# A change to a kernel

A Trainium2 kernel in Tile for eight cores. Each change is traced through the code before it is run; then its result is given, and at the end why.

## The inputs

From the reference program:

~~~python
kernel_name = 'mk_conv_seq_d1_conv_nhwc256_f00ea6'
~~~

The reference program's inputs, by name, type and shape, before any split over the cores:

~~~text
x: bfloat16 [16, 64, 64, 256]
L0_conv_qkv_w: bfloat16 [256, 768]
L0_conv_qkv_b: bfloat16 [768]
L0_conv_proj_w: bfloat16 [256, 256]
L0_conv_proj_b: bfloat16 [256]
L0_conv_n1_w: bfloat16 [256]
L0_conv_n1_b: bfloat16 [256]
L0_conv_n2_w: bfloat16 [256]
L0_conv_n2_b: bfloat16 [256]
L0_conv_mlp_w1: bfloat16 [256, 512]
L0_conv_mlp_b1: bfloat16 [512]
L0_conv_mlp_w2: bfloat16 [512, 256]
L0_conv_mlp_b2: bfloat16 [256]
~~~

## The kernel

This version passes the check below.

~~~python
import math
import ml_dtypes
import numpy as np
import concourse.bass as bass
import concourse.tile as tile
from concourse import mybir
from concourse.libnrt import ArmIdentity
from concourse.kernels.custom_comms.operand import get_peer_info
BF = mybir.dt.bfloat16
F32 = mybir.dt.float32
U16 = mybir.dt.uint16
ACT = mybir.ActivationFunctionType
ALU = mybir.AluOpType
POOL = mybir.EngineType.Pool
SP = mybir.EngineType.SP
NARM = 512
Q0 = [0, 9, 18, 27, 36, 45, 54]
QN = [9, 9, 9, 9, 9, 9, 10]
K0 = [0, 8, 17, 26, 35, 44, 53]
STYPE = [0, 1, 1, 1, 1, 1, 2]
SCALE = 32 ** -0.5
BIG = -30000.0
LIFT = 24.0
def input_shard_spec():
    return {"x": (("core_a", "core_b", "hbm"), None, None, None)}
def _rel(s, i):
    return min(max(i - 1, 0), 61) - K0[s]
def _runs(s):
    step = 3 if QN[s] == 9 else 2
    return [list(range(b, b + step)) for b in range(0, 6, step)] + [[6]]
def _mask_tables():
    left = np.zeros((128, 128), np.float32)
    for r in range(9):
        for a in range(11):
            for b in range(11):
                if not (r <= a <= r + 2):
                    left[r, a * 11 + b] = BIG
                if not (r <= b <= r + 2):
                    left[9 + r, a * 11 + b] = BIG
    left[18] = LIFT / SCALE
    offs = {}
    cols = []
    o = 0
    for ty, s in ((0, 0), (1, 1), (2, 6)):
        for blocks in _runs(s):
            offs[(ty, blocks[0])] = o
            for i in range(Q0[s], Q0[s] + QN[s]):
                for blk, j in [(b, j) for b in blocks for j in range(Q0[b], Q0[b] + QN[b])]:
                    v = np.zeros(32, np.float32)
                    v[_rel(s, i)] = 1.0
                    v[9 + _rel(blk, j)] = 1.0
                    v[18] = 1.0
                    cols.append(v)
                    o += 1
    right = np.stack(cols, axis=1)
    l4 = np.zeros((128, 128), np.float32)
    r4 = np.zeros((128, o), np.float32)
    for g in range(4):
        l4[32 * g:32 * g + 32] = left[:32]
        r4[32 * g:32 * g + 32] = right
    return l4, r4, offs, o
def kernel(tc, ins, outs):
    nc = tc.nc
    I = {k.replace("L0_conv_", ""): v for k, v in ins.items()}
    x2d = I["x"].rearrange("b h w c -> (b h w) c")
    out2d = outs[0].rearrange("b h w c -> (b h w) c")
    l4, r4, moffs, mtot = _mask_tables()
    l4_d = nc.inline_tensor(l4.astype(ml_dtypes.bfloat16), name="mask_left")
    r4_d = nc.inline_tensor(r4.astype(ml_dtypes.bfloat16), name="mask_right")
    eye_d = nc.inline_tensor(np.eye(128, dtype=np.float32), name="eye128")
    log2pa = {}
    for k in range(NARM):
        a = ArmIdentity(k, n=NARM)
        log2pa[(a.node_id_4, a.logical)] = a.pa
    from contextlib import ExitStack
    es = ExitStack()
    with es:
        sb = lambda name, bufs: es.enter_context(tc.sbuf_pool(name=name, bufs=bufs))
        order = ExitStack()
        order.enter_context(tc.manual_schedule(engines={mybir.EngineType.Activation, mybir.EngineType.PE}))
        cp = sb("const", 1)
        xp = sb("xp", 16)
        hp = sb("hp", 1)
        h1p = sb("h1p", 3)
        h2p = sb("h2p", 4)
        qkp = sb("qkp", 2)
        vp = sb("vp", 2)
        dp = es.enter_context(tc.tile_pool(name="dp", bufs=1, space=bass.MemoryType.DRAM))
        pp = sb("pp", 2)
        rp = sb("rp", 2)
        tp = sb("tp", 2)
        up = sb("up", 3)
        gp = sb("gp", 3)
        op = sb("op", 2)
        mp = sb("mp", 1)
        sp = sb("sp", 2)
        psS = es.enter_context(tc.psum_pool(name="psS", bufs=1))
        psO = es.enter_context(tc.psum_pool(name="psO", bufs=1))
        psW = es.enter_context(tc.psum_pool(name="psW", bufs=3))
        xT = [[xp.tile([128, 2, 512], BF, name=f"xT{i}_{j}", tag="xT") for j in range(8)] for i in range(2)]
        def load(img):
            for j in range(8):
                nc.sync.dma_start_transpose(xT[img][j][:], x2d[img * 4096 + j * 512: img * 4096 + (j + 1) * 512, :])
        def const(shape, dt, name):
            return cp.tile(shape, dt, name=name)
        wqkv_raw = gp.tile([128, 2, 768], BF, name="wqkv_raw", tag="G")
        w1_raw = gp.tile([128, 2, 512], BF, name="w1_raw", tag="G")
        wp_raw = gp.tile([128, 2, 256], BF, name="wp_raw", tag="G")
        wqkv = const([128, 2, 768], BF, "wqkv")
        wp = const([128, 2, 256], BF, "wp")
        w1 = const([128, 2, 512], BF, "w1")
        w2 = const([128, 4, 256], BF, "w2")
        vecs = const([128, 18], BF, "vecs")
        vecf = const([128, 18], F32, "vecf")
        b1c = const([128, 4], BF, "b1c")
        stats = const([128, 32], F32, "stats")
        nstat = [0]
        def stat():
            nstat[0] += 1
            return {"accum_out": stats[:, nstat[0] - 1:nstat[0]]} if nstat[0] <= 32 else {}
        b2b = const([128, 2, 256], BF, "b2b")
        ident = const([128, 128], BF, "ident")
        ml = const([128, 128], BF, "ml")
        mr = const([128, mtot], BF, "mr")
        ones = const([128, 32], BF, "ones")
        qkb = const([128, 2], F32, "qkb")
        pbe = const([128, 2], F32, "pbe")
        b1e = const([128, 4], F32, "b1e")
        vbb = const([128, 2], BF, "vbb")
        SET = "natural_log_exp_and_others"
        def load(img, js):
            for j in js:
                nc.sync.dma_start_transpose(xT[img][j][:], x2d[img * 4096 + j * 512: img * 4096 + (j + 1) * 512, :])
        nc.scalar.preload_act_table_set(SET)
        with nc.allow_non_contiguous_dma("small vectors"):
            vec = lambda nm, c, n, q: q.dma_start(vecs[:, c:c + n], I[nm].rearrange("(m p) -> p m", p=128))
            load(0, range(2))
            vec("n1_w", 0, 2, nc.scalar)
            nc.sync.dma_start(wqkv_raw[:], I["qkv_w"].rearrange("(k p) m -> p k m", p=128))
            vec("n1_b", 2, 2, nc.scalar)
            vec("qkv_b", 8, 6, nc.scalar)
            load(0, range(2, 4))
            nc.sync.dma_start(ml[:], l4_d[:])
            nc.sync.dma_start(mr[:], r4_d[:])
            load(0, range(4, 8))
            vec("n2_w", 4, 2, nc.gpsimd)
            vec("n2_b", 6, 2, nc.gpsimd)
            vec("proj_b", 14, 2, nc.gpsimd)
            nc.gpsimd.dma_start(ident[:], eye_d[:])
            nc.sync.dma_start(wp_raw[:], I["proj_w"].rearrange("(k p) m -> p k m", p=128))
            nc.sync.dma_start(w1_raw[:], I["mlp_w1"].rearrange("(k p) m -> p k m", p=128))
            nc.sync.dma_start(w2[:], I["mlp_w2"].rearrange("(k p) m -> p k m", p=128))
            nc.sync.dma_start(b1c[:], I["mlp_b1"].rearrange("(m p) -> p m", p=128))
            for t in range(2):
                nc.sync.dma_start(b2b[:, t, :], I["mlp_b2"][:].partition_broadcast(128))
        load(1, range(8))
        nc.vector.memset(ones[:], 2.0 ** -68)
        def fold0():
            nc.vector.tensor_copy(vecf[:, 0:4], vecs[:, 0:4])
            nc.vector.tensor_copy(vecf[:, 8:14], vecs[:, 8:14])
            for k in range(2):
                nc.vector.tensor_scalar(wqkv[:, k, 0:512], wqkv_raw[:, k, 0:512], vecf[:, k:k + 1], None, op0=ALU.mult)
                nc.vector.tensor_scalar(wqkv[:, k, 512:768], wqkv_raw[:, k, 512:768], vecf[:, k:k + 1], 2.0 ** -64, op0=ALU.mult, op1=ALU.mult)
        def fold_bias(dst, w, m, src, add):
            pb = psW.tile([128, 512], F32, name="pw", tag="w")
            for k in range(2):
                nc.tensor.matmul(pb[:, 0:1], w[:, k, m * 128:(m + 1) * 128], src[k], start=(k == 0), stop=(k == 1))
            nc.vector.tensor_tensor(dst, pb[:, 0:1], add, op=ALU.add)
        def fold1():
            n1b = [vecs[:, 2 + k:3 + k] for k in range(2)]
            for m in range(2):
                fold_bias(qkb[:, m:m + 1], wqkv_raw, m, n1b, vecf[:, 8 + m:9 + m])
            for m in range(2):
                fold_bias(vbb[:, m:m + 1], wqkv_raw, 4 + m, n1b, vecf[:, 12 + m:13 + m])
        def fold2():
            nc.vector.tensor_scalar(wp[:], wp_raw[:], 2.0 ** -68, None, op0=ALU.mult)
            nc.vector.tensor_copy(vecf[:, 4:8], vecs[:, 4:8])
            nc.vector.tensor_copy(vecf[:, 14:16], vecs[:, 14:16])
            for k in range(2):
                nc.vector.tensor_scalar(w1[:, k, :], w1_raw[:, k, :], vecf[:, 4 + k:5 + k], None, op0=ALU.mult)
            for m in range(2):
                fold_bias(pbe[:, m:m + 1], wp_raw, m, [vbb[:, k:k + 1] for k in range(2)], vecf[:, 14 + m:15 + m])
            for m in range(4):
                fold_bias(b1e[:, m:m + 1], w1_raw, m, [vecs[:, 6 + k:7 + k] for k in range(2)], b1c[:, m:m + 1])
        class Asinh:
            def __init__(self, dst, src, before=None, sq=None, mul=None):
                self.dst, self.src, self.before = dst, src, before
                self.sq, self.mul = sq or nc.gpsimd, mul or nc.gpsimd
            def prep(self):
                if self.before:
                    self.before()
                self.u = up.tile([128, 2, 512], F32, name="u", tag="u")
                self.sq.tensor_tensor(self.u[:], self.src[:], self.src[:], op=ALU.mult)
            def ln(self):
                nc.scalar.activation(self.u[:], self.u[:], ACT.Ln, bias=1.0)
            def p1(self):
                self.ln()
                self.root()
            def root(self):
                u, x = self.u, self.src
                nc.scalar.activation(u[:], u[:], ACT.Exp, scale=0.5)
                sg = tp.tile([128, 2, 512], BF, name="sg", tag="sg")
                nc.vector.tensor_scalar(sg[:].bitcast(U16), x[:].bitcast(U16), 0x7FFF, None, op0=ALU.bitwise_and)
                nc.vector.tensor_tensor(u[:], sg[:], u[:], op=ALU.add)
            def p2(self):
                u, x = self.u, self.src
                sg = tp.tile([128, 2, 512], BF, name="sn", tag="sn", bufs=3)
                d = self.dst()
                L = tp.tile([128, 2, 512], BF, name="L", tag="L")
                nc.scalar.activation(L[:], u[:], ACT.Ln)
                nc.vector.tensor_scalar(sg[:].bitcast(U16), x[:].bitcast(U16), 0x8000, 0x3F80, op0=ALU.bitwise_and, op1=ALU.bitwise_or)
                v = lambda t: t[:].rearrange("p k (r c) -> p k r c", c=64)
                self.mul.tensor_tensor(d, v(L), v(sg), op=ALU.mult)
        big = lambda nm: hp.tile([128, 64, 2, 64], BF, name=nm)
        Qi, Ki = big("Qi"), big("Ki")
        H1 = {}
        Vd = [dp.tile([4096, 256], BF, name=f"Vd{i}") for i in range(2)]
        A = [big("A")] * 2
        H2 = {}
        G = {}
        def chunk_out(store, img, j, pool, nm):
            def make():
                store[img, j] = h = pool.tile([128, 2, 512], BF, name=nm, tag=nm)
                return h[:].rearrange("p k (r c) -> p k r c", c=64)
            return make
        def a1(img, j, sq=None, mul=None):
            return Asinh(chunk_out(H1, img, j, h1p, "h1"), xT[img][j], sq=sq, mul=mul)
        def proj(img, j):
            for m in range(2):
                ps = psW.tile([128, 512], F32, name="pw", tag="w")
                for hh in range(2):
                    nc.tensor.matmul(ps[:].rearrange("p (r c) -> p r c", c=64), wp[:, hh, m * 128:(m + 1) * 128],
                                     A[img][:, 8 * j:8 * j + 8, hh, :], start=(hh == 0), stop=(hh == 1))
                xt = xT[img][j]
                nc.vector.scalar_tensor_tensor(xt[:, m, :], ps[:], pbe[:, m:m + 1], xt[:, m, :], op0=ALU.add, op1=ALU.add, **stat())
        def a2(img, j, sq=None, mul=None):
            return Asinh(chunk_out(H2, img, j, h2p, "h2"), xT[img][j], before=lambda: proj(img, j), sq=sq, mul=mul)
        def qkv(img, j):
            h = H1[img, j]
            Vst = vp.tile([128, 4, 256], BF, name="Vst", tag="Vst")
            def vproj(i):
                ps = psW.tile([128, 512], F32, name="pw", tag="w")
                for t in range(2):
                    for k in range(2):
                        nc.tensor.matmul(ps[:, t * 256:(t + 1) * 256], h[:, k, (2 * i + t) * 128:(2 * i + t + 1) * 128],
                                         wqkv[:, k, 512:768], start=(k == 0), stop=(k == 1))
                if j < 2 and img == 0:
                    nc.scalar.activation(Vst[:, 2 * i:2 * i + 2, :], ps[:].rearrange("p (t c) -> p t c", t=2), ACT.Copy)
                else:
                    nc.vector.tensor_copy(Vst[:, 2 * i:2 * i + 2, :], ps[:].rearrange("p (t c) -> p t c", t=2))
                if i == 1:
                    nc.sync.dma_start(Vd[img][j * 512:(j + 1) * 512, :].rearrange("(t p) c -> p t c", p=128), Vst[:])
            def proj_to(dst, m, bias):
                ps = psW.tile([128, 512], F32, name="pw", tag="w")
                for k in range(2):
                    nc.tensor.matmul(ps[:], wqkv[:, k, m * 128:(m + 1) * 128], h[:, k, :], start=(k == 0), stop=(k == 1))
                d = dst[:, 8 * j:8 * j + 8, m % 2, :]
                p = ps[:].rearrange("p (r c) -> p r c", c=64)
                if bias:
                    nc.vector.tensor_scalar(d, p, qkb[:, m:m + 1], None, op0=ALU.add)
                else:
                    nc.vector.tensor_copy(d, p)
            return [lambda: vproj(0), lambda: vproj(1), lambda: proj_to(Ki, 2, False), lambda: proj_to(Ki, 3, False),
                    lambda: proj_to(Qi, 0, True), lambda: proj_to(Qi, 1, True)]
        def windows(img, s):
            Kt = qkp.tile([128, 2, 7, 121], BF, name="Kt", tag="K")
            Vt = vp.tile([128, 7, 256], BF, name="Vt", tag="V")
            vd = Vd[img][:].rearrange("(r c) d -> r c d", c=64)
            for b in range(7):
                nc.sync.dma_start(Vt[:121, b, :], vd[K0[s]:K0[s] + 11, K0[b]:K0[b] + 11, :])
            for b in range(7):
                nc.gpsimd.tensor_copy(Kt[:, :, b, :].rearrange("p k (r c) -> p k r c", c=11),
                                      Ki[:, K0[s]:K0[s] + 11, :, K0[b]:K0[b] + 11].rearrange("p r k c -> p k r c"))
            return head_groups(img, s, (Kt, Vt))
        class HG:
            def __init__(self, img, s, blocks, hhs, QKV):
                self.img, self.s, self.blocks, self.hhs = img, s, blocks, hhs
                self.Kt, self.Vt = QKV
                self.nr = QN[s]
                self.w = sum(QN[b] for b in blocks)
                self.n = self.nr * self.w
                self.shift = None
                self.m = self.n * len(hhs)
            def block(self, t, b):
                o = Q0[b] - Q0[self.blocks[0]]
                return t.rearrange("p (r c) -> p r c", c=self.w)[:, :, o:o + QN[b]]
            def at(self, t, hh, g):
                o = self.hhs.index(hh) * self.n
                return t[:121, g, o:o + self.n]
            def true_max(self):
                n, nr = self.n, self.nr
                self.shift = mp.tile([128, 256], BF, name="shift", tag="shift")
                ones_row = mp.tile([128, 128], BF, name="ones_row", tag="ones_row")
                nc.vector.memset(ones_row[:], 1.0)
                self.ones_row = ones_row
                for e, hh in enumerate(self.hhs):
                    for b in self.blocks:
                        w = QN[b]
                        nq = nr * w
                        Qp = mp.tile([128, 100], BF, name="Qp", tag="Qp")
                        nc.vector.tensor_copy(Qp[:, :nq].rearrange("p (r c) -> p r c", c=w),
                                              Qi[:, Q0[self.s]:Q0[self.s] + nr, hh, Q0[b]:Q0[b] + w])
                        mo = moffs[(STYPE[self.s], self.blocks[0])]
                        mrb = self.block(mr[:, mo:mo + n], b)
                        sh = self.block(self.shift[:, e * n:e * n + n], b)
                        Mp = mp.tile([128, 100], BF, name="Mp", tag="Mp")
                        nc.vector.tensor_copy(Mp[:, :nq].rearrange("p (r c) -> p r c", c=w), mrb)
                        for g in range(4):
                            rows = slice(32 * g, 32 * g + 32)
                            ps = psW.tile([128, 512], F32, name="pw", tag="w")
                            nc.tensor.matmul(ps[:nq, :121], Mp[32 * g:32 * g + 19, :nq], ml[32 * g:32 * g + 19, :121],
                                             start=True, stop=False, tile_position=(32 * g, 0))
                            nc.tensor.matmul(ps[:nq, :121], Qp[rows, :nq], self.Kt[rows, hh, b, :],
                                             start=False, stop=True, tile_position=(32 * g, 0))
                            top = mp.tile([128, 1], F32, name="top", tag="top")
                            nc.vector.tensor_reduce(top[:nq], ps[:nq, :121], axis=mybir.AxisListType.X, op=ALU.max)
                            nc.vector.tensor_scalar(top[:nq], top[:nq], -LIFT / SCALE, None, op0=ALU.add)
                            neg = mp.tile([128, 32], BF, name="neg", tag="neg")
                            nc.vector.tensor_scalar(neg[:nq, :], ones[:nq, :], top[:nq, 0:1], -(2.0 ** 68), op0=ALU.mult, op1=ALU.mult)
                            pt = psW.tile([128, 512], F32, name="pw", tag="w")
                            nc.tensor.matmul(pt[rows, :nq], neg[:nq, :], ident[:nq, :nq], start=True, stop=True, tile_position=(0, 32 * g))
                            nc.vector.tensor_copy(sh[rows], pt[rows, :nq].rearrange("p (r c) -> p r c", c=w))
            def scores(self):
                n, nr = self.n, self.nr
                mo = moffs[(STYPE[self.s], self.blocks[0])]
                self.S = S = psS.tile([128, 4, 512], F32, name="S", tag="S")
                for hh in self.hhs:
                    for g in range(4):
                        nc.tensor.matmul(self.at(S, hh, g), ml[32 * g:32 * g + 19, :121], mr[32 * g:32 * g + 19, mo:mo + n],
                                         start=True, stop=False, tile_position=(32 * g, 0))
                    if self.shift is not None:
                        o = self.hhs.index(hh) * n
                        for g in range(4):
                            nc.tensor.matmul(self.at(S, hh, g), self.ones_row[32 * g:32 * g + 1, :121],
                                             self.shift[32 * g:32 * g + 1, o:o + n], start=False, stop=False, tile_position=(32 * g, 0))
                    for b in self.blocks:
                        w = QN[b]
                        for g in range(4):
                            nc.tensor.matmul(self.block(self.at(S, hh, g), b),
                                             self.Kt[32 * g:32 * g + 32, hh, b, :],
                                             Qi[32 * g:32 * g + 32, Q0[self.s]:Q0[self.s] + nr, hh, Q0[b]:Q0[b] + w],
                                             start=False, stop=(b == self.blocks[-1]), tile_position=(32 * g, 0))
            def exp(self):
                self.P = P = pp.tile([128, 4, 243], BF, name="P", tag="P")
                nc.scalar.activation(P[:121, :, :self.m], self.S[:121, :, :self.m], ACT.Exp, scale=SCALE)
            def pv(self):
                n, P = self.n, self.P
                self.O = O = psO.tile([128, 512], F32, name="O", tag="O")
                for e, hh in enumerate(self.hhs):
                    for g in range(4):
                        nc.tensor.matmul(O[32 * g:32 * g + 32, 256 + e * n:256 + e * n + n], ones[:121, :32], self.at(P, hh, g),
                                         start=True, stop=True, tile_position=(0, 32 * g))
                for e, hh in enumerate(self.hhs):
                    for b in self.blocks:
                        w = QN[b]
                        for g in range(4):
                            nc.tensor.matmul(self.block(O[32 * g:32 * g + 32, e * n:e * n + n], b),
                                             self.Vt[:121, b, hh * 128 + 32 * g:hh * 128 + 32 * g + 32],
                                             self.block(self.at(P, hh, g), b),
                                             start=True, stop=True, tile_position=(0, 32 * g))
            def norm_ln(self):
                n = self.n * len(self.hhs)
                self.r = rp.tile([128, 256], F32, name="r", tag="r")
                nc.scalar.activation(self.r[:, :n], self.O[:, 256:256 + n], ACT.Ln)
            def norm(self):
                self.norm_ln()
                self.norm_out()
            def norm_out(self):
                n, nr, s, O, r = self.n * len(self.hhs), self.nr, self.s, self.O, self.r
                nc.scalar.activation(r[:, :n], r[:, :n], ACT.Exp, scale=-1.0)
                rows = A[self.img][:, Q0[s]:Q0[s] + nr]
                c0 = Q0[self.blocks[0]]
                for e, hh in enumerate(self.hhs):
                    src = lambda t: t[:, e * self.n:(e + 1) * self.n].rearrange("p (r c) -> p r c", c=self.w)
                    nc.vector.scalar_tensor_tensor(rows[:, :, hh, c0:c0 + self.w], src(r), 2.0 ** 64, src(O), op0=ALU.mult, op1=ALU.mult)
        def head_groups(img, s, QKV):
            *runs, last = _runs(s)
            return [HG(img, s, run, [hh], QKV) for hh in range(2) for run in runs] + [HG(img, s, last, [0, 1], QKV)]
        def mlp1(img, j):
            g = gp.tile([128, 4, 512], BF, name="G", tag="G")
            h2 = H2[img, j]
            for m in range(4):
                if m == 3:
                    ps = psO.tile([128, 512], F32, name="O", tag="O")
                else:
                    ps = psW.tile([128, 512], F32, name="pw", tag="w")
                for k in range(2):
                    nc.tensor.matmul(ps[:], w1[:, k, m * 128:(m + 1) * 128], h2[:, k, :], start=(k == 0), stop=(k == 1))
                nc.scalar.activation(g[:, m, :], ps[:], ACT.Gelu, bias=b1e[:, m:m + 1])
            G[img, j] = g
        def gelu_batch(chunks):
            nc.scalar.preload_act_table_set("gelu_and_others")
            for img, j in chunks:
                mlp1(img, j)
            nc.scalar.preload_act_table_set(SET)
        opened = []
        OT = {}
        def open_send():
            st = sp.tile([128, 7, 1024], BF, name="st", tag="st")
            cm = tc.collective(replica_groups=[list(range(8))], shared_outs=[st[:]], sems=1, alternate_barrier_sems=True)
            opened.append((cm, cm.__enter__(), st))
        def mlp2(img, j, i):
            if i == 0:
                open_send()
                OT[img, j] = op.tile([128, 1024], BF, name="ot", tag="ot")
            ot = OT[img, j]
            g, xt = G[img, j], xT[img][j]
            ps = psW.tile([128, 512], F32, name="pw", tag="w")
            for t in range(2):
                tt = 2 * i + t
                for k in range(4):
                    nc.tensor.matmul(ps[:, t * 256:(t + 1) * 256], g[:, k, tt::4], w2[:, k, :], start=(k == 0), stop=False)
                for c in range(2):
                    nc.tensor.matmul(ps[:, t * 256 + c * 128:t * 256 + (c + 1) * 128],
                                     xt[:, c, tt::4], ident[:], start=False, stop=(c == 1))
            nc.vector.tensor_tensor(ot[:, i * 512:(i + 1) * 512], ps[:], b2b[:].rearrange("p t c -> p (t c)"), op=ALU.add)
            if i == 1:
                send(img, j * 512, ot)
        def send(img, tok, ot):
            dst = lambda q: out2d[(q * 2 + img) * 4096 + tok:(q * 2 + img) * 4096 + tok + 512, :].rearrange("(p t) c -> p (t c)", t=4)
            cm, cc, st = opened.pop()
            sem = cc.sems[0]
            for arm in tc.SwitchCoreId([POOL, SP], n=NARM):
                r = arm.logical % 8
                base = arm.logical - r
                root = log2pa[(arm.node_id_4, base)]
                if r != 0:
                    pi = get_peer_info(arm.pa, root)
                    cc.remote_dma(st[:, r - 1, :], ot[:], remote_sem=sem, pid=pi.peer_pid,
                                  routing_id=pi.peer_routing_id, dma_engine_mask=pi.peer_dma_mask)
                else:
                    tot = sum(bin(get_peer_info(log2pa[(arm.node_id_4, base + q)], arm.pa).peer_dma_mask).count("1") for q in range(1, 8))
                    cc.wait_entry_barrier(synchronizes=[st[:]])
                    cc.wait_inc(sem, tot, acquire=[st[:]])
                    nc.sync.dma_start(dst(0), ot[:])
                    for q in range(1, 8):
                        nc.sync.dma_start(dst(q), st[:, q - 1, :])
            cm.__exit__(None, None, None)
        V = nc.vector
        au = [a1(0, j, V, V) for j in range(2)] + [a1(0, j) for j in (2, 3)]
        with tc.manual_schedule(engines={mybir.EngineType.DVE}):
            au[0].prep()
            au[0].ln()
            au[1].prep()
            au[0].root()
            au[1].ln()
            au[1].root()
            fold0()
            au[0].p2()
            au[1].p2()
            w0, w1_ = qkv(0, 0), qkv(0, 1)
            fold1()
            for w in (w0[2], w0[0], w0[3], w0[1], w1_[2], w1_[0], w1_[3], w1_[1], w0[4], w1_[4], w0[5], w1_[5]):
                w()
            cur = windows(0, 0)
            cur[0].scores()
            fold2()
        au[2].prep()
        au[2].ln()
        au[2].root()
        au[3].prep()
        au[2].p2()
        parts = {}
        def qkv_part(c, i):
            if i == 0:
                parts[c] = qkv(c // 8, c % 8)
            parts[c][i]()
        plan_a2 = {1 + j: [(0, j)] for j in range(6)}
        plan_a2[7] = [(0, 6), (0, 7)]
        for j in range(6):
            plan_a2[8 + j] = [(1, j)]
        gelu_after = {3: [(0, 0), (0, 1), (0, 2)], 6: [(0, 3), (0, 4), (0, 5)], 7: [(0, 6), (0, 7)],
                      10: [(1, 0), (1, 1), (1, 2)], 12: [(1, 3), (1, 4)]}
        pcs = []
        prev = None
        pend = None
        ahead = a1(0, 4)
        ahead.prep()
        for g in range(14):
            img, s = divmod(g, 7)
            after, wq = [], []
            for c in ([2, 3] if g == 0 else [g + 3] if g < 6 else [9, 10] if g == 6 else [g + 4]):
                if c < 16:
                    wq += [lambda c=c, i=i: qkv_part(c, i) for i in range(6)]
            N = len(cur)
            pos = [0, 1, 2, 3, 4] if N == 5 else [0, 1, 2, 4, 6]
            fills = [[] for _ in range(N)]
            mine = [a2(i, j, nc.vector, nc.vector if g in gelu_after or g == 13 else None) for i, j in plan_a2.get(g, [])]
            extra = a1(1, 3) if g == 6 else None
            u1, ahead = ahead, None
            if g == 0:
                fills[0] += [au[3].ln, au[3].root]
                fills[2] += [au[3].p2, u1.ln, u1.root]
                fills[4] += [u1.p2]
                u1 = None
            elif u1:
                fills[pos[0]] += [u1.ln, u1.root]
            if pend:
                fills[pos[1]].append(pend.p2)
            pend = None
            if len(mine) == 2:
                fills[pos[2]] += [mine[0].ln, mine[0].root]
                fills[pos[3]] += [u1.p2, mine[1].ln, mine[1].root]
                fills[pos[4]].append(mine[0].p2)
                pend = mine[1]
            else:
                if u1:
                    fills[pos[2]].append(u1.p2)
                if mine:
                    fills[3] += [mine[0].ln, mine[0].root]
                    pend = mine[0]
                if extra:
                    fills[4] += [extra.ln, extra.root]
                    fills[6] += [extra.p2]
            wslots = [[] for _ in range(N)]
            for i, w in enumerate(wq):
                wslots[[0, 0, 1, 1, 2, 2, 3, 3, 3, 4, 4, 4][i] if g == 0 else [1, 1, 2, 2, 3, 3, 4, 4, 5, 5, 6, 6][i]].append(w)
            quota = -(-len(pcs) // (min([b for b in gelu_after if b >= g], default=13) - g + 1))
            want = min(quota, 4)
            for i in range(N):
                hg = cur[i]
                hg.exp()
                if i == (3 if g == 0 else 5 if g == 6 else 1) and g < 13:
                    after = windows(*divmod(g + 1, 7))
                if i + 1 < N:
                    cur[i + 1].scores()
                elif after:
                    after[0].scores()
                if prev:
                    prev.norm_ln()
                if prev and fills[i]:
                    fills[i].pop(0)()
                if prev:
                    prev.norm_out()
                for f in fills[i]:
                    f()
                for w in wslots[i][:1]:
                    w()
                hg.pv()
                prev = hg
                for w in wslots[i][1:]:
                    w()
                if i <= 1 and len(mine) > i:
                    mine[i].prep()
                for _ in range(i in {0: (), 1: (3,), 2: (0, 3), 3: (0, 1, 3), 4: (1, 2, 3, 4) if N == 7 else (0, 1, 2, 3)}[want]):
                    if pcs and quota > 0:
                        mlp2(*pcs.pop(0))
                        quota -= 1
                if extra and i == 2:
                    extra.prep()
                c = g + 5 if g < 6 else g + 6
                if i == pos[3] and c < 16:
                    ahead = a1(c // 8, c % 8)
                    ahead.prep()
            while pcs and (g == 13 or g in gelu_after):
                mlp2(*pcs.pop(0))
            cur = after
            if g in gelu_after or g == 13:
                prev.norm()
                prev = None
            if g in gelu_after:
                if pend:
                    pend.p2()
                pend = None
                gelu_batch(gelu_after[g])
                pcs += [(im, j, i) for im, j in gelu_after[g] for i in range(2)]
        okm = const([128, 2, 32], F32, "okm")
        okc = const([128, 8], F32, "okc")
        oks = const([128, 8, 8], F32, "oks")
        one = const([128, 1], F32, "one")
        bad = const([1, 8], mybir.dt.int32, "bad")
        def exchange():
            nc.vector.memset(one[:], 1.0)
            nc.vector.tensor_scalar(okm[:, 0, :], stats[:], 3.0e38, None, op0=ALU.is_le)
            nc.vector.tensor_scalar(okm[:, 1, :], stats[:], -3.0e38, None, op0=ALU.is_ge)
            nc.vector.tensor_reduce(okc[:, 0:1], okm[:].rearrange("p a b -> p (a b)"), axis=mybir.AxisListType.X, op=ALU.add)
            nc.vector.tensor_copy(okc[:, 1:8], okc[:, 0:1].broadcast_to([128, 7]))
            with tc.collective(replica_groups=[list(range(8))], shared_outs=[oks[:]], sems=1, alternate_barrier_sems=True) as cc:
                inc = cc.remote_dma_broadcast_einops(oks[:], okc[:], remote_sem=cc.sems[0], repeat="R p f -> S p R f")
                cc.wait_inc(cc.sems[0], inc, acquire=[oks[:]])
        def decide():
            ps = psW.tile([128, 512], F32, name="pw", tag="w")
            nc.tensor.matmul(ps[0:1, 0:8], one[:], oks[:, :, 0], start=True, stop=True)
            short = mp.tile([1, 8], F32, name="short", tag="short")
            nc.vector.tensor_scalar(short[:], ps[0:1, 0:8], float(128 * 64), None, op0=ALU.is_lt)
            worst = mp.tile([1, 8], F32, name="worst", tag="worst")
            nc.vector.tensor_reduce(worst[:, 0:1], short[:], axis=mybir.AxisListType.X, op=ALU.max)
            nc.vector.tensor_copy(bad[:, 0:1], worst[:, 0:1])
        V = nc.vector
        tail = [a2(1, 6, V, V), a2(1, 7, V, V)]
        pend.p2()
        tail[0].prep()
        gelu_batch([(1, 5)])
        tail[1].prep()
        mlp2(1, 5, 0)
        mlp2(1, 5, 1)
        tail[0].ln()
        tail[0].root()
        tail[1].ln()
        tail[1].root()
        tail[0].p2()
        exchange()
        tail[1].p2()
        nc.scalar.preload_act_table_set("gelu_and_others")
        mlp1(1, 6)
        mlp2(1, 6, 0)
        mlp2(1, 6, 1)
        mlp1(1, 7)
        decide()
        mlp2(1, 7, 0)
        mlp2(1, 7, 1)
        order.close()
        def redo(img):
            nc.scalar.preload_act_table_set(SET)
            for j in range(8):
                xr = op.tile([128, 1024], BF, name="ot", tag="ot")
                t0 = img * 4096 + j * 512
                nc.sync.dma_start(xr[:].rearrange("p (t c) -> p t c", t=4), x2d[t0:t0 + 512, :].rearrange("(t p) c -> p t c", p=128))
                for k in range(2):
                    ps = psW.tile([128, 512], F32, name="pw", tag="w")
                    for t in range(4):
                        nc.tensor.matmul(ps[:, t * 128:(t + 1) * 128], xr[:, t * 256 + k * 128:t * 256 + (k + 1) * 128], ident[:],
                                         start=True, stop=True)
                    nc.vector.tensor_copy(xT[img][j][:, k, :], ps[:])
                u = a1(img, j)
                u.prep()
                u.p1()
                u.p2()
                for w in qkv(img, j):
                    w()
            for s in range(7):
                for hg in windows(img, s):
                    hg.true_max()
                    hg.scores()
                    hg.exp()
                    hg.pv()
                    hg.norm()
            for j in range(8):
                u = a2(img, j)
                u.prep()
                u.p1()
                u.p2()
                gelu_batch([(img, j)])
                mlp2(img, j, 0)
                mlp2(img, j, 1)
        flag = nc.values_load(bad[0:1, 0:1], min_val=0, max_val=1)
        with tc.If(flag):
            with tc.manual_schedule(engines={mybir.EngineType.Activation}):
                for img in range(2):
                    redo(img)
~~~

## The check

Each version is built for the chip and then run in the instruction-level simulator with its race detector on. The run must end, and the outputs must be finite and agree with the reference within bounds. A version can fail by a data race, a semaphore race, a deadlock, NaN or inf, wrong values, a read of memory that it has not written, or a refusal by the build. The simulator fills memory that was never written with NaN and refuses most reads of bytes that still belong to an earlier tile. Tile gives a tile its slot at its first write; tiles of one tag take their slots in the order in which the code first writes them, while other ready work may be reordered; a deadlock over slots is found when the kernel is built. The race detector takes semaphore waits and drains, with what follows from them, as order. Queue order serves between TensorE's matmuls and transposes, except in the row-tile case below; on another engine it does not order a compute instruction's write after an earlier compute instruction's read, whatever the distance. It also counts as data races, when nothing orders them, two engines on one PSUM bank and 32-partition quadrant, reads included; two matmuls from different row tiles of one tiling mode into one bank and quadrant; and two Pool instructions in which different Q7 cores both read or both write the same 16 partitions, the cores being counted from each operand's start partition. A wait on an engine's compute instruction covers its earlier compute instructions. Most reads of SBUF or PSUM bytes last written under another tensor's name are refused, padding included.

## Change 1, to the kernel above

~~~diff
--- before.py
+++ after.py
@@ -197,8 +197,12 @@
                 self.ln()
                 self.root()
             def root(self):
+                self.root_exp()
+                self.root_add()
+            def root_exp(self):
+                nc.scalar.activation(self.u[:], self.u[:], ACT.Exp, scale=0.5)
+            def root_add(self):
                 u, x = self.u, self.src
-                nc.scalar.activation(u[:], u[:], ACT.Exp, scale=0.5)
                 sg = tp.tile([128, 2, 512], BF, name="sg", tag="sg")
                 nc.vector.tensor_scalar(sg[:].bitcast(U16), x[:].bitcast(U16), 0x7FFF, None, op0=ALU.bitwise_and)
                 nc.vector.tensor_tensor(u[:], sg[:], u[:], op=ALU.add)
@@ -438,6 +442,8 @@
             cm.__exit__(None, None, None)
         V = nc.vector
         au = [a1(0, j, V, V) for j in range(2)] + [a1(0, j) for j in (2, 3)]
+        au[2].prep()
+        au[3].prep()
         with tc.manual_schedule(engines={mybir.EngineType.DVE}):
             au[0].prep()
             au[0].ln()
@@ -448,18 +454,16 @@
             fold0()
             au[0].p2()
             au[1].p2()
+            au[2].ln()
+            au[2].root_exp()
             w0, w1_ = qkv(0, 0), qkv(0, 1)
             fold1()
             for w in (w0[2], w0[0], w0[3], w0[1], w1_[2], w1_[0], w1_[3], w1_[1], w0[4], w1_[4], w0[5], w1_[5]):
                 w()
             cur = windows(0, 0)
             cur[0].scores()
+            au[2].root_add()
             fold2()
-        au[2].prep()
-        au[2].ln()
-        au[2].root()
-        au[3].prep()
-        au[2].p2()
         parts = {}
         def qkv_part(c, i):
             if i == 0:
@@ -489,7 +493,7 @@
             extra = a1(1, 3) if g == 6 else None
             u1, ahead = ahead, None
             if g == 0:
-                fills[0] += [au[3].ln, au[3].root]
+                fills[0] += [au[2].p2, au[3].ln, au[3].root]
                 fills[2] += [au[3].p2, u1.ln, u1.root]
                 fills[4] += [u1.p2]
                 u1 = None
@@ -514,7 +518,7 @@
                     fills[6] += [extra.p2]
             wslots = [[] for _ in range(N)]
             for i, w in enumerate(wq):
-                wslots[[0, 0, 1, 1, 2, 2, 3, 3, 3, 4, 4, 4][i] if g == 0 else [1, 1, 2, 2, 3, 3, 4, 4, 5, 5, 6, 6][i]].append(w)
+                wslots[[1, 1, 1, 2, 2, 2, 3, 3, 3, 4, 4, 4][i] if g == 0 else [1, 1, 2, 2, 3, 3, 4, 4, 5, 5, 6, 6][i]].append(w)
             quota = -(-len(pcs) // (min([b for b in gelu_after if b >= g], default=13) - g + 1))
             want = min(quota, 4)
             for i in range(N):
~~~

### Trace

1. Hunks in order.
 - Hunk 1: `root` becomes `root_exp` (one ScalarE Exp in place on `self.u`) followed by `root_add` (tile `sg`, tag "sg", two DVE operations, the second on `u`).
 - Hunk 2: `au[2].prep()` and `au[3].prep()` now stand before the DVE `manual_schedule` block. Each makes a tile of tag "u" in pool `up` and squares `xT[0][2]` or `xT[0][3]` on gpsimd.
 - Hunk 3: `au[2].ln()` and `au[2].root_exp()` go after `au[1].p2()`, `au[2].root_add()` goes after `cur[0].scores()`, and the five old lines after `fold2()` are gone.
 - Hunk 4: `au[2].p2` becomes the first entry of `fills[0]` at g = 0.
 - Hunk 5: the g = 0 list for `wslots` changes from slots 0..4 to 1..4.

2. Hunk 1 by itself. `root` calls `self.root_exp()` and then `self.root_add()`. For every caller that still uses `root`, the order is Exp on `u`, mask into `sg`, add into `u`, the same as in the old body. `root_add` rebinds `u, x = self.u, self.src`, so both names exist, and `root_exp` uses `self.u` directly. Operands and dtypes are unchanged, so the split is neutral.

3. Chain of `au[2]` after the move. `prep` writes `u`, `ln` applies Ln with bias 1.0, `root_exp` applies Exp with scale 0.5, `root_add` adds |x|, and `p2` in `fills[0]` takes Ln into `L` and writes `H1[0,2]`. The arithmetic order is intact: Exp comes before the add in code, and the add comes before the last Ln. Tile follows the accesses to `u`, so the cross-engine waits are generated. No value is read before it is written here.

4. Who reads `H1[0,2]`, and when? `qkv(0, 2)` is called by `qkv_part(2, 0)`. With the new list, i = 0, 1, 2 go to slot 1 and i = 3, 4, 5 to slot 2, so c = 2 is projected in trips 1 and 2. `fills[0]` is emitted in trip 0: `prev` is None there, so nothing is popped, and `for f in fills[i]: f()` runs `au[2].p2`, `au[3].ln`, `au[3].root`. `H1[0,2]` is therefore set before `h = H1[img, j]` in trip 1. For c = 3, i = 6..11 map to 3, 3, 3, 4, 4, 4, and `au[3].p2` is in `fills[2]`, a trip earlier. No KeyError arises, and the old slot 0 use is properly emptied.

5. Tag "h1" with `h1p` bufs 3. The order is H1(0,0), H1(0,1), H1(0,2) in trip 0, then H1(0,3) in trip 2, then H1(0,4) in trip 4. H1(0,3) needs the slot of H1(0,0), whose readers `w0[...]` were all emitted inside the manual block, before the g loop. H1(0,4) needs the slot of H1(0,1), whose readers are also there. That tag holds.

6. Tag "u": `up = sb("up", 3)`, three slots, and each tile is taken by the first write in `prep`, `self.sq.tensor_tensor(self.u[:], ...)`. Question: who holds slots in the new order? The code now first writes u for `au[2]`, then `au[3]`, then `au[0]`, then `au[1]`, because the two preps precede the block. Tiles of one tag are first written in code order, so slot 0 goes to `au[2]`, slot 1 to `au[3]`, slot 2 to `au[0]`. The fourth, `au[1].u`, needs one of these released.

7. When can each be released? The last access of `u` in each object is in `p2`: `nc.scalar.activation(L[:], u[:], ACT.Ln)`.
 - `au[2].u`: that Ln is now in `fills[0]`, after the whole block.
 - `au[3].u`: that Ln is in `fills[2]` of g = 0.
 - `au[0].u`: that Ln is in `au[0].p2()`, after `fold0()`.

8. Can `au[0].p2` run before `au[1].prep`? The outer `manual_schedule` names Activation and PE, so ScalarE keeps code order: `au[0].ln`, the Exp of `au[0].root`, `au[1].ln`, the Exp of `au[1].root`, then the Ln of `au[0].p2`. That last Ln stands behind `au[1].ln`, which reads and writes `au[1].u`, which `au[1].prep` must first write. So the release of slot 2 waits on `au[1].ln`, that waits on `au[1].prep`, and that waits on a slot. The inner block fixes DVE as well: `au[1].prep` (sq is V) comes before `au[0].root`'s add, so `au[0].u` would not even reach its last reader on that queue without `au[1].prep` passing first.

9. Do the other two slots break the cycle? The Ln of `au[2].p2` is on ScalarE, behind `au[1].ln` in the same fixed order, and it also needs `au[2].root_add`, a DVE operation placed after `au[1].prep` in the fixed DVE order. The Ln of `au[3].p2` comes later still. All three holders release only after instructions that need the fourth tile. The cycle is closed with no alternative path.

10. Could the Pool squares be postponed so that `au[0]` and `au[1]` take their slots first? Pool is not in a manual schedule, so its instructions may move against other ready work. But first writes within one tag follow code order, and `au[2].prep` and `au[3].prep` are written first. `au[0].prep` therefore has to come after them in tag order. In the earlier text the order was 0, 1, 2, 3: the fourth, `au[3].u`, waited only for `au[0].p2`, which lay before it on ScalarE, so no cycle existed there.

11. Remaining places, briefly. The `sg` tiles (2 buffers) are written and last read on DVE by adjacent operations, so the moved `root_add` takes a slot freed by an earlier `root`. The `sn` and `L` tiles of `au[2].p2` follow those of `au[0]` and `au[1]` in order. The removed lines carried no explicit wait. No tile grew, so space is unaffected. PSUM use by `cur[0].scores()` is untouched by a DVE addition that reads `u` and `xT` only.

12. Weighing. The value chain and the new slot list hold, but tag "u" has three slots, and four tiles must be live before any one can be released, with ScalarE and DVE both in fixed order. This does not depend on timing, so it is met on every schedule, while the build allocates slots. The expected outcome is a deadlock over slots, reported when the kernel is built.

Verdict before the run: it deadlocks (chance of passing: 4 in 100).

### Result

The version deadlocked.

~~~text
concourse.bass_interp.DeadlockException: Deadlock detected!
Tile pw_281 (needed by I-282, InstMatmult from kernel.py::167) is waiting for a slot of tag 'w' of pool 'psW' (bufs=3); all of that tag's slots are held by pw_269, pw_273, pw_277.
Tile u_236 (needed by I-237, InstTensorTensor from kernel.py::193) is waiting for a slot of tag 'u' (without tag= or offset=, a tile's tag is its name) of pool 'up' (bufs=3); all of that tag's slots are held by u_227, u_229, u_233.
If the tiles on a line above must be live at the same time, raise bufs= for their tag or give some of them another tag.
Core 0, ins I-240, InstTensorScalarPtr from kernel.py::207 deadlocked waiting for instruction I-237, InstTensorTensor from kernel.py::193 to start in instruction I-240
Core 0, ins I-241, InstTensorTensor from kernel.py::208 deadlocked waiting for instruction I-240, InstTensorScalarPtr from kernel.py::207 to complete in instruction I-241
Core 0, ins I-242, InstActivation from kernel.py::195 deadlocked waiting for instruction I-237, InstTensorTensor from kernel.py::193 to complete in instruction I-242
Core 0, ins I-243, InstActivation from kernel.py::203 deadlocked waiting for instruction I-242, InstActivation from kernel.py::195 to complete in instruction I-243
Core 0, ins I-245, InstTensorScalarPtr from kernel.py::207 deadlocked waiting for instruction I-241, InstTensorTensor from kernel.py::208 to start in instruction I-245
Core 0, ins I-245, InstTensorScalarPtr from kernel.py::207 deadlocked waiting for instruction I-240, InstTensorScalarPtr from kernel.py::207 to start in instruction I-245
Core 0, ins I-246, InstTensorTensor from kernel.py::208 deadlocked waiting for instruction I-245, InstTensorScalarPtr from kernel.py::207 to complete in instruction I-246
Core 0, ins I-246, InstTensorTensor from kernel.py::208 deadlocked waiting for instruction I-243, InstActivation from kernel.py::203 to complete in instruction I-246
[cut]
~~~

## Trying a fix

Steps 6 to 9 found it: the full tag 'u' line is theirs, with u_236 and I-237 being `au[1].prep`. The psW line follows: pw_281 is the fourth `fold_bias` tile of `fold1`, while the adds freeing pw_269, pw_273 and pw_277 queue on DVE behind I-237.

~~~diff
--- before.py
+++ after.py
@@ -443,10 +443,9 @@
         V = nc.vector
         au = [a1(0, j, V, V) for j in range(2)] + [a1(0, j) for j in (2, 3)]
-        au[2].prep()
-        au[3].prep()
         with tc.manual_schedule(engines={mybir.EngineType.DVE}):
             au[0].prep()
             au[0].ln()
             au[1].prep()
+            au[2].prep()
             au[0].root()
             au[1].ln()
@@ -454,4 +453,5 @@
             fold0()
             au[0].p2()
+            au[3].prep()
             au[1].p2()
             au[2].ln()
~~~

Tag "u" is again first written in the order 0, 1, 2, 3. The fourth tile waits only for the Ln of `au[0].p2`, which needs no later tile. The fifth, for `a1(0, 4)`, waits for `au[1].p2`; the sixth, in trip 3, waits for `au[2].p2` in trip 0. The new risk is the early ScalarE Ln waiting on a Pool square, which needs only its slot and `xT[0][2]`. Ki and Qi of chunk 2 are complete in trip 2, before `windows(0, 1)`. Chance of passing: 91 in 100.

The patched version passed the check.

The run confirms that the deadlock over tag "u" is gone, and the `pw` wait with it, though the patched version was not run on a chip. The patch cures the fault. It gives up the squares of `au[2]` and `au[3]` ahead of the block; by the code, moving `au[3].prep()` alone would free the cycle, a split that this run did not test. The early `ln` and `root_exp`, the later `p2` and the new slot list stay.

## Why change 1 failed

The rule that decides the case is stated with the check: tiles of one tag are first written in code order. The count is in the code, `up = sb("up", 3)`, so the fourth first write needs a tile whose last reader can run without it. Before the change the fourth was `au[3].u`, emitted after `au[0].p2()`, and that protected these lines.

On a chip. The build stops while the instructions are being ordered, so no program exists and nothing reaches a chip.

The trace in hindsight. The forecast of a deadlock was right. Steps 6 to 9 decided it, and they hold. Step 10, on whether Pool could postpone its squares, rests on the stated first-write order, and the result bears it out. The trace did not foresee the `pw` line, which is secondary: it is gone once the order of the "u" tiles is mended. Steps 4, 5 and 11 dealt with the later reads and tags. The failing run could not test them, while the patched version keeps the lines they discuss and passes.

To carry over. When a change hoists a tile's first write ahead of others of the same tag, list the tag's first writes in code order, count them against `bufs`, and check that at least one holder's last reader can run, under the fixed engine orders, before the tile beyond the last slot is written.
